# A change to a kernel

A Trainium2 kernel in raw Bass. Each change is traced through the code before it is run; then its result is given, and at the end why.

## The inputs

From the reference program:

~~~python
kernel_name = 'mk_prb_d1_jaxref_r4_92fa31'
~~~

The reference program's inputs, by name, type and shape:

~~~text
L0_attn_x: float32 [2, 1024, 512]
L0_attn_Wq: float32 [512, 512]
L0_attn_Wk: float32 [512, 512]
L0_attn_Wv: float32 [512, 512]
L0_attn_Wo: float32 [512, 512]
L0_ffn_router_weight: float32 [8, 512]
L0_ffn_e_score_correction_bias: float32 [8]
L0_ffn_gate_w: float32 [8, 352, 512]
L0_ffn_up_w: float32 [8, 352, 512]
L0_ffn_down_w: float32 [8, 512, 352]
L0_ffn_shared_gate_w: float32 [704, 512]
L0_ffn_shared_up_w: float32 [704, 512]
L0_ffn_shared_down_w: float32 [512, 704]
~~~

## The kernel

This version passes the check below. Parts that the changes do not touch are left out, as marked.

~~~python
import concourse.bass as bass
from concourse import mybir
from contextlib import ExitStack
F32 = mybir.dt.float32
F32R = mybir.dt.float32r
BF16 = mybir.dt.bfloat16
I32 = mybir.dt.int32
ALU = mybir.AluOpType
ACT = mybir.ActivationFunctionType
AX = mybir.AxisListType
B, S, D = 2, 1024, 512
T = B * S
H, DK = 16, 32
P = 128
NT = T // P
KC = D // P
TBW = 512
NTB = T // TBW
E, F = 8, 352
NSH = 2
NST = (2 * T + E * (P - 1)) // P
NSLOT = NST * P
FCH = [(0, 128), (128, 128), (256, 96)]
NORM_SLOTS, YS = 4, 4
FIRST_AT = [1, 6, 11]
ROW_SLOTS, GS = 8, 4
# ... lines 27 to 29 left out
MASKED = -1e30
def wait(eng, sem, value):
    if not (isinstance(value, int) and value <= 0):
        eng.wait_ge(sem, value)
def pipeline(eng, count, unroll, stages, back=0):
    deepest = max(lag for lag, _ in stages)
    first = max(1, -(-(deepest + back) // unroll))
    last = count // unroll
    def step(i, c):
        for lag, stage in stages:
            turn, at = divmod(c - lag, unroll)
            if isinstance(i, int):
                if 0 <= unroll * (i + turn) + at < count:
                    stage(i + turn, at)
            else:
                stage(i + turn, at)
    for i in range(min(first, last)):
        for c in range(unroll):
            step(i, c)
    if last > first:
        with eng.Fori(first, last) as i:
            for c in range(unroll):
                step(i, c)
    for c in range(count - unroll * last + deepest):
        step(last + c // unroll, c % unroll)
def moe_attention_kernel(nc, x, wqk, wv, wo, router, bias, gate, up, down, sgate, sup, sdown, out):
# ... lines 56 to 59 left out
    xn_dram = nc.dram_tensor("xn_rows", [T + P, D], F32, kind="Internal").ap()
    slots_dram = nc.dram_tensor("slots", [NSLOT, 2], F32, kind="Internal").ap()
    xt_dram = nc.dram_tensor("xt_blocks", [NTB, P, 2, KC, TBW], F32, kind="Internal").ap()
    with ExitStack() as ctx:
        ident = ctx.enter_context(nc.sbuf_tensor("ident", [P, P], F32))
        slot_of = ctx.enter_context(nc.sbuf_tensor("slot_of", [P, NT, 2], I32))
        entry = ctx.enter_context(nc.sbuf_tensor("entry", [P, NT, 2, 2], F32))
# ... lines 67 to 72 stand in the diff
            return [ctx.enter_context(nc.semaphore(f"{name}{k}")) for k in range(n)]
# ... lines 74 to 76 left out
        qk_stored = counters("qk_stored", 2)
        (xt_stored,) = counters("xt_stored", 1)
        y_stored = counters("y_stored", YS)
        rows = ctx.enter_context(nc.sbuf_tensor("rows", [P, ROW_SLOTS], I32))
        rows_ready, experts_ready = counters("routed_input", 2)
# ... lines 82 to 84 left out
        with ExitStack() as shared_ctx:
# ... lines 86 to 89 left out
            chosen, weight, earlier_of = [
                shared_ctx.enter_context(nc.sbuf_tensor(name, [P, NT, E], F32))
                for name in ("chosen", "weight", "earlier_of")]
            count_of = shared_ctx.enter_context(nc.sbuf_tensor("count_of", [P, 1, E], F32))
            with nc.sbuf_tensor("xt_hi", [P, KC, T], F32R) as xt_hi, \
                    nc.sbuf_tensor("xt_lo", [P, KC, T], F32R) as xt_lo:
# ... lines 96 to 100 left out
            attend_phase(nc, x, ident, qk_hi, qk_lo, v_dram, row_dram, xt_dram, shared_w, sgate,
                         sup, sdown, chosen, weight, earlier_of, count_of, slot_of, entry,
                         slot_table, expert_of, slots_dram, out, work, qk_stored, xt_stored)
# ... lines 104 to 112 stand in the diff
    def sbuf(name, shape, dt=F32):
        return ctx.enter_context(nc.sbuf_tensor(name, shape, dt))
    def psum(name, shape):
        return ctx.enter_context(nc.psum_tensor(name, shape, F32))
    def sem(name):
        return ctx.enter_context(nc.semaphore(name))
# ... lines 119 to 124 left out
    at = len(FCH) * e
# ... lines 126 to 128 left out
def norm_phase(nc, x, wv, xt_hi, xt_lo, ident, v_dram, xn_dram, out, work, v_stored,
               xn_stored, zeros_stored, router, r_hi, r_lo, passed):
    with ExitStack() as ctx:
        sbuf, psum, sem = allocator(nc, ctx)
        U = NORM_SLOTS
# ... lines 134 to 145 left out
        r_raw = sbuf("r_raw", [P, KC, E])
# ... lines 147 to 156 left out
        wv_hi_ready = sem("wv_hi_ready")
        wv_lo_ready = sem("wv_lo_ready")
# ... lines 159 to 167 left out
        hi_ready = sem("hi_ready")
        lo_ready = sem("lo_ready")
        v_done = sem("v_done")
        r_loaded = sem("r_loaded")
        r_hi_ready = sem("r_hi_ready")
        r_lo_ready = sem("r_lo_ready")
        v_hi_ready = sem("v_hi_ready")
        v_lo_ready = sem("v_lo_ready")
        zeros_ready = sem("zeros_ready")
        with nc.Block() as block:
# ... lines 178 to 209 left out
            def _(dve):
# ... lines 211 to 255 left out
                def split_wv(i, c):
                    if isinstance(i, int) and i == 0 and c == 0:
                        dve.wait_ge(wv_hi_ready, 1)
                        nc.vector.tensor_tensor(wv_lo[:, :, :], wv_raw[:, :, :],
                                                wv_hi[:, :, :].bitcast(F32),
                                                ALU.subtract).then_inc(wv_lo_ready, 1)
                pipeline(dve, NT, U, [
                    (1, invert), (0, statistics), (1, scale), (2, lo), (0, mean_and_variance),
                    (2, split_wv), (4, v_lo), (0, add_eps), (2, save_lo)], back=U)
                dve.wait_ge(r_hi_ready, 1)
                nc.vector.tensor_tensor(r_lo[:, :, :], r_raw[:, :, :], r_hi[:, :, :].bitcast(F32),
                                        ALU.subtract).then_inc(r_lo_ready, 1)
            @block.scalar
            def _(act):
                def split_wv(i, c):
                    if isinstance(i, int) and i == 0 and c == 0:
                        act.wait_ge(wv_loaded, 16)
                        nc.scalar.activation(wv_hi[:, :, :], wv_raw[:, :, :],
                                             ACT.Copy).then_inc(wv_hi_ready, 1)
# ... lines 275 to 290 left out
                def v_hi(i, c):
# ... lines 292 to 294 left out
                    nc.scalar.activation(v_stage[:, c, :, 0:DK],
                                         ps_v[c][:, :].rearrange("p (h d) -> p h d", h=H),
                                         ACT.Copy).then_inc(v_hi_ready, 1)
                pipeline(act, NT, U, [(0, root), (1, hi), (1, split_wv), (1, save_hi), (3, v_hi)])
                act.wait_ge(r_loaded, 16)
                nc.scalar.activation(r_hi[:, :, :], r_raw[:, :, :], ACT.Copy).then_inc(r_hi_ready, 1)
            @block.tensor
            def _(pe):
                pe.wait_ge(ident_ready, 1)
                def transpose(i, c):
# ... lines 305 to 327 left out
def project_phase(nc, wqk, r_hi, r_lo, bias, xt_hi, xt_lo, ident, chosen, weight, earlier_of, count_of,
                  shared_w, sgate, sup, sdown, qk_hi, qk_lo, work, norm_stored, zeros_stored,
                  qk_stored, xt_dram, xt_stored):
    with ExitStack() as ctx:
        sbuf, psum, sem = allocator(nc, ctx)
        U = 2
        CH = 2 * D // P
# ... lines 335 to 343 left out
        sd_raw = sbuf("sd_raw", [P, len(FCH), D])
        bias_b = sbuf("bias_b", [P, 1, E])
        score = sbuf("score", [P, NT, E])
# ... lines 347 to 354 left out
        earlier = sbuf("earlier", [P, P], BF16)
# ... lines 356 to 362 left out
        stored = qk_stored
# ... lines 364 to 372 left out
        q_lo_ready = sem("q_lo_ready")
        routing = sem("routing")
        weighing = sem("weighing")
        shared_loaded = sem("shared_loaded")
        shared_hi_ready = sem("shared_hi_ready")
        shared_lo_ready = sem("shared_lo_ready")
        ones_ready = sem("ones_ready")
        earlier_ready = sem("earlier_ready")
        chosen_ready = sem("chosen_ready")
        ranks_done = sem("ranks_done")
        with nc.Block() as block:
            @block.sync
# ... lines 385 to 440 left out
            def _(pe):
# ... lines 442 to 468 left out
                        last.then_inc(q_done, 1)
                def ranks(i, c):
                    if isinstance(i, int) and i == 2 and c == 1:
                        pe.wait_ge(chosen_ready, 1)
                        pe.wait_ge(earlier_ready, 1)
                        nc.tensor.matmul(ps_rank[:, :, :], earlier[:, :], chosen_bf[:, :, :], start=True,
                                         stop=False)
                        for t in range(NT - 1):
                            later = NT - 1 - t
# ... lines 478 to 486 left out
            def _(pool):
                nc.gpsimd.memset(ones[:, :], 1.0).then_inc(ones_ready, 1)
                pool.wait_ge(ones_ready, 1)
                nc.gpsimd.affine_select(out=earlier[:, :], in_=ones[:, :], compare_op=ALU.is_gt,
                                        fill=0.0, base=0, pattern=[[1, P]],
                                        channel_multiplier=-1).then_inc(earlier_ready, 1)
                steps = [0]
                def then(instruction):
                    steps[0] += 1
# ... lines 496 to 524 left out
                pool.wait_ge(shared_loaded, 64)
                w = FCH[-1][1]
                for n, (raw, (hi, lo)) in enumerate(zip((sg_raw, su_raw), shared_w)):
                    nc.gpsimd.tensor_copy(hi[:, :, :], raw[:, :, :]).then_inc(shared_hi_ready, 1)
                    pool.wait_ge(shared_hi_ready, n + 1)
                    nc.gpsimd.tensor_tensor(lo[:, :, :], raw[:, :, :], hi[:, :, :].bitcast(F32),
                                            ALU.subtract).then_inc(shared_lo_ready, 1)
                hi, lo = shared_w[2]
                for n, part in ((2, (slice(0, P), slice(0, 2))), (3, (slice(0, w), slice(2, 3)))):
                    at = (*part, slice(0, D))
                    nc.gpsimd.tensor_copy(hi[at], sd_raw[at]).then_inc(shared_hi_ready, 1)
                    pool.wait_ge(shared_hi_ready, n + 1)
                    nc.gpsimd.tensor_tensor(lo[at], sd_raw[at], hi[at].bitcast(F32),
                                            ALU.subtract).then_inc(shared_lo_ready, 1)
            @block.vector
            def _(dve):
                def split(i, c):
                    t = U * i + c
                    wait(dve, w_hi_ready, t + 1)
                    nc.vector.tensor_tensor(w_lo[:, c], w_raw[:, c], w_hi[:, c].bitcast(F32),
                                            ALU.subtract).then_inc(w_lo_ready, 1)
# ... lines 546 to 592 left out
def attend_phase(nc, x, ident, q_hi, q_lo, v_dram, row_dram, xt_dram, shared_w, sgate, sup, sdown,
                 chosen, weight, earlier_of, count_of, slot_of, entry, slot_table, expert_of,
                 slots_dram, out, attended, qk_stored, xt_stored):
    HS = 4
    NB = 12
    HEADS = B * H
    STEPS = HEADS * NB
    QT = S // P
    ROWS = 3 * DK
    VW = 2 * DK + 2
    BLOCKS = [(0, 0), (0, 2), (0, 1), (0, 3),
              (1, 0), (1, 6), (1, 1), (1, 5), (1, 2), (1, 7), (1, 3), (1, 4)]
    PIECES = [(t, k0, min(TBW, P * (t + 1) - k0)) for t, k0 in (
        (6, 0), (5, 0), (6, TBW), (7, 0), (7, TBW), (2, 0), (4, 0), (3, 0), (1, 0), (0, 0),
        (4, TBW), (5, TBW))]
# ... lines 608 to 615 stand in the diff
# ... lines 616 to 618 left out
    DIAGONAL = [n for n, (qb, kt) in enumerate(BLOCKS) if kt >= 4 * qb]
    def span(n):
        qb, kt = BLOCKS[n]
        first = max(0, (kt - 4 * qb) * P)
        return first, TBW - first
    def count(of, s):
        return len(of) * (s // NB) + sum(n <= s % NB for n in of)
    NF = len(FCH)
# ... lines 627 to 631 left out
    def step_cost(s):
# ... lines 633 to 642 stand in the diff
            cost += 270
        return cost
# ... lines 645 to 668 left out
    with ExitStack() as ctx:
        sbuf, psum, sem = allocator(nc, ctx)
        qs = sbuf("qs", [P, HS, S], F32R)
        ks = sbuf("ks", [P, HS, S], F32R)
# ... lines 673 to 681 stand in the diff
        o_copy = sbuf("o_copy", [VW, 2, TBW])
        o_part = sbuf("o_part", [P, 4, DK])
        o_sum = sbuf("o_sum", [P, 4, DK])
        o_inv = sbuf("o_inv", [P, 4, 1])
# ... lines 686 to 691 left out
        hid = sbuf("hid", [P, TBW])
# ... lines 693 to 702 left out
        started = sbuf("started", [P, NST, E])
        slot = sbuf("slot", [P, NT, E])
# ... lines 705 to 711 stand in the diff
        ps_o = psum("ps_o", [P, TBW])
        ps_x = psum("ps_x", [P, TBW])
        ps_ot = ps_x[:, 0:4 * VW].rearrange("p (q w) -> p q w", q=4)
# ... lines 715 to 719 left out
# ... lines 720 to 725 stand in the diff
# ... lines 726 to 732 left out
        pv_done = sem("pv_done")
        o_copied = sem("o_copied")
        o_turned = sem("o_turned")
        part_ready = sem("part_ready")
        sum_ready = sem("sum_ready")
        inv_ready = sem("inv_ready")
        o_ready = sem("o_ready")
        xt_loaded = sem("xt_loaded")
        gate_done = sem("gate_done")
# ... lines 742 to 747 left out
        y_done = sem("y_done")
# ... lines 749 to 755 left out
        d_hi_ready = sem("d_hi_ready")
        d_lo_ready = sem("d_lo_ready")
# ... lines 758 to 767 left out
        with nc.Block() as block:
            @block.sync
            def _(sp):
# ... lines 771 to 776 stand in the diff
                        sp.dma_start(qs[at, c, :].bitcast(F32), q_src[h * DK:(h + 1) * DK, cols]
# ... lines 778 to 805 left out
                def load_gate_up(k):
                    f0, w = FCH[k]
                    wait(sp, gu_lo_ready, 2 * k)
                    for n, src in enumerate((sgate, sup)):
                        sp.dma_start(gu_raw[:, n, :, 0:w], src[1, :, :, f0:f0 + w]
                                     ).then_inc(gu_raw_loaded, 16)
# ... lines 812 to 819 stand in the diff
                    if g == 1:
                        sp.wait_ge(table_padded, 1)
                        sp.dma_start(slots_dram.rearrange("(j p) a -> p j a", p=P),
                                     slot_table[:, :, :]).then_inc(pads_stored, 16)
# ... lines 824 to 840 left out
            def _(pool):
# ... lines 842 to 958 left out
                nc.gpsimd.memset(scratch, 0.0).then_inc(consts_zeroed, 1)
                pool.wait_ge(consts_zeroed, 1)
                nc.gpsimd.affine_select(out=scratch, in_=scratch, compare_op=ALU.is_ge,
                                        fill=MASKED, base=0, pattern=[[1, P]],
                                        channel_multiplier=-1).then_inc(consts_zeroed, 1)
# ... lines 964 to 969 stand in the diff
                    if n in LO_POOL:
                        first, w = span(n)
# ... lines 972 to 987 left out
            def _(act):
# ... lines 989 to 1041 left out
                def split_shared(s):
# ... lines 1043 to 1049 left out
                    for k in DOWN_SPLIT_AT.get(s, ()):
                        f0, w = FCH[k]
                        act.wait_ge(y_done, 4 * (LAST + 1))
                        act.wait_ge(d_raw_loaded, 16 * (k + 1))
# ... lines 1054 to 1060 stand in the diff
                    gate_tanh(s)
# ... lines 1062 to 1064 left out
            def _(dve):
                def maximum(s):
                    g, c = s // NB, s // NB % HS
                    t, k0, w = PIECES[s % NB]
# ... lines 1069 to 1077 stand in the diff
                                                maxima[:, c, QT:QT + 4],
                                                ALU.max).then_inc(max_ready, 1)
                def lo(s):
# ... lines 1081 to 1089 left out
                def normalize(s):
# ... lines 1091 to 1097 left out
                    wait(dve, o_ready, o)
                    if o == 0:
                        for stored in qk_stored:
                            dve.wait_ge(stored, 32 * (2 * D // P // len(qk_stored)))
                    nc.vector.reciprocal(o_inv[:, :, :], ps_ot[:, :, 2 * DK:2 * DK + 1]).then_inc(inv_ready, 1)
                    nc.vector.tensor_copy(o_part[:, :, :], ps_ot[:, :, DK:2 * DK]).then_inc(part_ready, 1)
                    dve.wait_ge(part_ready, o + 1)
                    nc.vector.tensor_tensor(o_sum[:, :, :], ps_ot[:, :, 0:DK], o_part[:, :, :],
                                            ALU.add).then_inc(sum_ready, 1)
                    dve.wait_ge(inv_ready, o + 1)
                    dve.wait_ge(sum_ready, o + 1)
                    tiles = slice(b * QT + 4 * half, b * QT + 4 * half + 4)
                    nc.vector.tensor_tensor(attended[:, tiles, h * DK:(h + 1) * DK], o_sum[:, :, :],
                                            o_inv[:, :, :].broadcast_to([P, 4, DK]),
                                            ALU.mult).then_inc(o_ready, 1)
                def gate(s):
# ... lines 1114 to 1143 left out
                def split_shared(s):
# ... lines 1145 to 1151 left out
                    for k in DOWN_SPLIT_AT.get(s - 1, ()):
                        f0, w = FCH[k]
                        dve.wait_ge(d_hi_ready, k + 1)
                        nc.vector.tensor_tensor(sd_lo[0:w, k, :], d_raw[0:w, k, :],
                                                sd_hi[0:w, k, :].bitcast(F32),
                                                ALU.subtract).then_inc(d_lo_ready, 1)
# ... lines 1158 to 1170 stand in the diff
                turned = {"rows": 0, "outputs": 0}
                def maximum(s):
                    g, c = s // NB, s // NB % HS
                    t, k0, w = PIECES[s % NB]
# ... lines 1175 to 1187 stand in the diff
                    g, c = s // NB, s // NB % HS
# ... lines 1189 to 1287 left out
                def shared(s):
                    for f in range(FILLED[s], FILLED[s + 1]):
                        unit, m = divmod(f, PER_UNIT)
                        if m < UP_END[-1]:
                            gate_or_up(unit, m)
                        else:
# ... lines 1294 to 1304 stand in the diff
              slot_table, rows, rows_ready, xn_dram, gathered, passed, expert_loaded):
    with ExitStack() as ctx:
        sbuf, psum, sem = allocator(nc, ctx)
        U = YS
        R = 2
# ... lines 1310 to 1316 left out
        ps_y = [psum(f"ps_ay{n}", [P, D]) for n in range(R)]
# ... lines 1318 to 1325 left out
        y_done = sem("a_y_done")
        added = sem("a_added")
        with nc.Block() as block:
# ... lines 1329 to 1400 left out
            def _(pe):
# ... lines 1402 to 1409 left out
                def multiply(i, c):
# ... lines 1411 to 1414 left out
                    for k in range(KC):
                        if isinstance(i, int) and i == 0 and c == 0:
                            pe.wait_ge(wo_lo_ready, k + 1)
                        for a, b in ((a_hi, wo_hi), (a_hi, wo_lo), (a_lo, wo_hi)):
                            last = nc.tensor.matmul(ps_y[c % R][:, :], a[:, c % R, k, :], b[:, k, :],
                                                    start=(n == 0), stop=(n == 3 * KC - 1))
# ... lines 1421 to 1427 stand in the diff
        U = ROW_SLOTS
        R = GS
        NF = len(FCH)
        xg = work[:, 0:R, :]
        y = work[:, R:2 * R, :]
        X = 2
# ... lines 1434 to 1443 stand in the diff
        ps_g = [psum(f"ps_rg{n}", [P, TBW]) for n in range(2)]
        ps_u = [psum(f"ps_ru{n}", [P, TBW]) for n in range(2)]
        ps_h = psum("ps_ht", [P, NF, P])
        ps_y = [psum(f"ps_ry{n}", [P, D]) for n in range(2)]
# ... lines 1448 to 1452 left out
        w_used = sem("rw_used")
# ... lines 1454 to 1460 stand in the diff
        def expert(eng, j):
# ... lines 1462 to 1467 stand in the diff
                for e in range(E):
                    sp.wait_ge(expert_loaded[e % len(FIRST_AT)], 64 * (e // len(FIRST_AT) + 1))
                    sp.sem_inc(experts_ready, 1)
# ... lines 1471 to 1474 left out
            def _(pool):
# ... lines 1476 to 1485 left out
                def scatter(i, c):
                    j = U * i + c
                    if isinstance(j, int) and j == 0:
                        for n in range(YS):
                            pool.wait_ge(y_stored[n], 16 * (NT // YS))
                    wait(pool, scattered, 16 * j)
                    wait(pool, y_ready, j + 1)
                    pool.sem_inc(passed, 1)
# ... lines 1494 to 1500 stand in the diff
                def turn_x(i, c):
                    j = U * i + c
                    wait(act, x_turned, j + 1)
                    wait(act, w_used, KC * (j - X + 1))
# ... lines 1505 to 1518 left out
                def gate_unit(i, c):
                    j = U * i + c
                    wait(act, w_used, KC * (j + 1))
# ... lines 1522 to 1529 stand in the diff
# ... lines 1530 to 1536 left out
                def hidden(i, c):
                    j = U * i + c
                    wait(dve, silu_ready, j + 1)
                    wait(dve, h_turned, j - HR + 1)
                    nc.vector.tensor_tensor(hid[:, c % HR, :], ps_u[c % 2][:, 0:F], silu[:, c % HR, :],
# ... lines 1542 to 1552 stand in the diff
                    wait(dve, scattered, 16 * (j - R + 1))
                    nc.vector.tensor_scalar(y[:, c % R, :], ps_y[c % 2][:, :],
# ... lines 1555 to 1561 left out
                def weights_lo(i, c, ks):
                    j = U * i + c
                    e = expert(dve, j)
                    for k in ks:
                        wait(dve, w_hi_ready, KC * j + k + 1)
                        nc.vector.tensor_tensor(w_lo[:, k, :], chunk(e, k),
                                                w_hi[:, k, :].bitcast(F32),
                                                ALU.subtract).then_inc(w_lo_ready, 1)
                def first_chunks(i, c):
# ... lines 1571 to 1578 stand in the diff
                    j = U * i + c
                    wait(pe, gathered[c % R], 16 * (U // R * i + c // R + 1))
# ... lines 1581 to 1585 left out
                def gate_up(i, c):
# ... lines 1587 to 1589 left out
                    for k in range(KC):
                        wait(pe, w_lo_ready, KC * j + k + 1)
                        for n, ps in enumerate((ps_g, ps_u)):
                            for a, b in ((xg_hi, w_hi), (xg_hi, w_lo), (xg_lo, w_hi)):
                                last = nc.tensor.matmul(
                                    ps[c % 2][:, 0:F], a[:, c % X, k, :], b[:, k, n * F:(n + 1) * F],
                                    start=(k == 0 and a is xg_hi and b is w_hi),
                                    stop=(k == KC - 1 and a is xg_lo))
                        last.then_inc(w_used, 1)
# ... lines 1599 to 1620 stand in the diff
# ... lines 1621 to 1659 left out
~~~

## The check

Each version is built for the chip and then run in the instruction-level simulator with its race detector on. The run must end, and the outputs must be finite and agree with the reference within bounds. A version can fail by a data race, a semaphore race, a deadlock, NaN or inf, wrong values, a read of memory that it has not written, or a refusal by the build. The simulator fills memory that was never written with NaN and refuses most reads of bytes that still belong to an earlier tile.

## Change 1, to the kernel above

~~~diff
--- before.py
+++ after.py
@@ -67,6 +67,7 @@
         slot_table = ctx.enter_context(nc.sbuf_tensor("slot_table", [P, NST, 2], F32))
         expert_of = ctx.enter_context(nc.sbuf_tensor("expert_of", [P, NST], I32))
         work = ctx.enter_context(nc.sbuf_tensor("work", [P, NT, D], F32))
+        work_at = nc.sbuf_base - NT * D * 4
         r_hi = ctx.enter_context(nc.sbuf_tensor("r_hi", [P, KC, E], F32R))
         r_lo = ctx.enter_context(nc.sbuf_tensor("r_lo", [P, KC, E], F32R))
         def counters(name, n):
@@ -104,9 +105,10 @@
         with nc.sbuf_tensor("gu_sb", [P, E * KC, 2 * F], F32) as gu_sb, \
                 nc.sbuf_tensor("d_sb", [P, E * len(FCH), D], F32) as d_sb, \
                 nc.sbuf_tensor("y_tile", [P, YS, D], F32) as y_tile:
+            y_at = nc.sbuf_base - YS * D * 4
             out_phase(nc, wo, gate, up, down, ident, work, gu_sb, d_sb, out, y_tile, y_stored,
                       slot_table, rows, rows_ready, xn_dram, gathered, passed, expert_loaded)
-            routed_phase(nc, gate, up, down, ident, gu_sb, d_sb, slot_table, expert_of, xn_dram,
+            routed_phase(nc, work_at, y_at, gate, up, down, ident, gu_sb, d_sb, slot_table, expert_of, xn_dram,
                          work, out, y_stored, rows, rows_ready, gathered, passed, expert_loaded,
                          experts_ready)
 def allocator(nc, ctx):
@@ -608,8 +610,8 @@
     AHEAD = 2 * NB
     LO_DVE = [4, 8]
     LO_POOL = [n for n in range(NB) if n not in LO_DVE]
-    EXP, HI, LO, VALUE = AHEAD + 1, AHEAD + 2, AHEAD + 3, AHEAD + 7
-    COPY, TURN, NORM = VALUE, VALUE + 2, VALUE + 3
+    EXP, HI, LO, VALUE = AHEAD, AHEAD + 1, AHEAD + 2, AHEAD + 6
+    COPY, TURN, NORM = VALUE + 1, VALUE + 2, VALUE + 3
     ROW = NB + 2
     DEEPEST = NORM
     ALL = STEPS + DEEPEST + 8
@@ -633,10 +635,10 @@
         cost = 0.0
         if s < STEPS:
             t, k0, w = PIECES[s % NB]
-            cost += w / 2.25 + (40 if k0 + w == P * (t + 1) else 0)
+            cost += w / 2.25
         if 0 <= s - AHEAD < STEPS:
             n = (s - AHEAD) % NB
-            cost += span(n)[1] / 2.25 + (40 if n in DIAGONAL else 0)
+            cost += span(n)[1] / 2.25 + (60 if n in DIAGONAL else 0)
         if 0 <= s - VALUE < STEPS:
             cost += 2 * span((s - VALUE) % NB)[1] / 2.25
         if 0 <= s - TURN < STEPS and (s - TURN) % NB in ENDS:
@@ -673,9 +675,11 @@
         vs = sbuf("vs", [P, HS, QT, VW], F32R)
         late = sbuf("late", [P, P], F32R)
         eye = sbuf("eye", [P, P], F32R)
+        causal = sbuf("causal", [P, TBW])
         maxima = sbuf("maxima", [P, HS, QT + 4])
         row_stage = sbuf("row_stage", [QT, HS, P], F32R)
         NP, NPH, NPL = 4, 6, 5
+        NM = 2
         prob = sbuf("prob", [P, NP, TBW])
         prob_hi = sbuf("prob_hi", [P, NPH, TBW], F32R)
         prob_lo = sbuf("prob_lo", [P, NPL, TBW], F32R)
@@ -705,7 +709,6 @@
         pick = sbuf("pick", [P, NT, E])
         before = sbuf("before", [P, NT, E])
         slot_ab = sbuf("slot_ab", [P, NT, 2])
-        NM = 2
         ps_m = [psum(f"ps_m{n}", [P, TBW]) for n in range(NM)]
         NS = 2
         ps_s = [psum(f"ps_s{n}", [P, TBW]) for n in range(NS)]
@@ -720,6 +723,7 @@
         row_loaded = [sem(f"row_loaded{n}") for n in range(2)]
         consts_ready = sem("consts_ready")
         consts_zeroed = sem("consts_zeroed")
+        causal_ready = sem("causal_ready")
         m_done = sem("m_done")
         m_read = sem("m_read")
         max_ready = sem("max_ready")
@@ -771,6 +775,10 @@
                 def load_head(g):
                     c, h, b = g % HS, g // B, g % B
                     wait(sp, s_done, NB * (g - HS + 1))
+                    if g % (B * P // DK) == 0:
+                        for chunk in (h * DK // P, (D + h * DK) // P):
+                            n = len(qk_stored)
+                            sp.wait_ge(qk_stored[chunk % n], 32 * (chunk // n + 1))
                     cols = slice(b * S, (b + 1) * S)
                     for n, (q_src, k_src) in enumerate(((q_hi, q_hi), (q_hi, q_lo), (q_lo, q_hi))):
                         at = slice(n * DK, (n + 1) * DK)
@@ -812,8 +820,6 @@
                 def load_shared_down(k):
                     f0, w = FCH[k]
                     sp.dma_start(d_raw[0:w, k, :], sdown[1, f0:f0 + w, :]).then_inc(d_raw_loaded, 16)
-                for stored in qk_stored:
-                    sp.wait_ge(stored, 32 * (2 * D // P // len(qk_stored)))
                 for g in range(HEADS + 4):
                     if g < HEADS:
                         load_head(g)
@@ -964,6 +970,12 @@
                 pool.wait_ge(consts_zeroed, 2)
                 nc.gpsimd.tensor_copy(late[:, :], scratch).then_inc(consts_ready, 1)
                 nc.gpsimd.tensor_copy(eye[:, :], ident[:, :]).then_inc(consts_ready, 1)
+                nc.gpsimd.memset(causal[:, :], 0.0).then_inc(consts_zeroed, 1)
+                pool.wait_ge(consts_zeroed, 3)
+                nc.gpsimd.affine_select(out=causal[:, TBW - P:], in_=causal[:, TBW - P:],
+                                        compare_op=ALU.is_ge, fill=MASKED, base=0,
+                                        pattern=[[-1, P]], channel_multiplier=1
+                                        ).then_inc(causal_ready, 1)
                 placing_steps = place()
                 def lo(s):
                     n = s % NB
@@ -1054,7 +1066,7 @@
                         nc.scalar.activation(sd_hi[0:w, k, :], d_raw[0:w, k, :],
                                              ACT.Copy).then_inc(d_hi_ready, 1)
                 for s in range(ALL):
-                    for lag, stage in ((EXP, exp), (ROW + 1, row), (COPY, copy_o), (HI, hi),
+                    for lag, stage in ((COPY, copy_o), (EXP, exp), (ROW + 1, row), (HI, hi),
                                        (ROW + 6, load_row)):
                         if 0 <= s - lag < STEPS:
                             stage(s - lag)
@@ -1069,9 +1081,15 @@
                     dve.wait_ge(m_done, s + 1)
                     if s % NB == 0:
                         wait(dve, row_turned, g - HS + 1)
-                    at = t if k0 + w == P * (t + 1) else QT + t - 4
-                    nc.vector.reduce_max(maxima[:, c, at:at + 1], ps_m[s % NM][:, 0:w],
-                                         AX.X).then_inc(m_read, 1)
+                    if s == 0:
+                        dve.wait_ge(causal_ready, 1)
+                    if k0 + w == P * (t + 1):
+                        nc.vector.tensor_tensor_reduce(
+                            ps_m[s % NM][:, 0:w], ps_m[s % NM][:, 0:w], causal[:, TBW - w:], 1.0, MASKED,
+                            ALU.add, ALU.max, maxima[:, c, t:t + 1]).then_inc(m_read, 1)
+                    else:
+                        nc.vector.reduce_max(maxima[:, c, QT + t - 4:QT + t - 3],
+                                             ps_m[s % NM][:, 0:w], AX.X).then_inc(m_read, 1)
                     if s % NB == NB - 1:
                         dve.wait_ge(m_read, s + 1)
                         nc.vector.tensor_tensor(maxima[:, c, 4:QT], maxima[:, c, 4:QT],
@@ -1158,13 +1176,13 @@
                 nc.vector.memset(ks[ROWS:ROWS + 1, :, :].bitcast(F32), 1.0).then_inc(consts_ready, 1)
                 nc.vector.memset(vs[:, :, :, 2 * DK:].bitcast(F32), 1.0).then_inc(consts_ready, 1)
                 for s in range(ALL):
-                    for lag, stage in ((NORM, normalize), (0, maximum), (LO, lo)):
-                        if 0 <= s - lag < STEPS:
-                            stage(s - lag)
                     gate(s)
                     hidden(s)
                     hidden_lo(s)
                     add(s)
+                    for lag, stage in ((NORM, normalize), (0, maximum), (LO, lo)):
+                        if 0 <= s - lag < STEPS:
+                            stage(s - lag)
                     split_shared(s)
             @block.tensor
             def _(pe):
@@ -1175,13 +1193,9 @@
                     if s % NB == 0:
                         pe.wait_ge(head_loaded[c], 96 * (g // HS + 1))
                     wait(pe, m_read, s - NM + 1)
-                    diagonal = k0 + w == P * (t + 1)
-                    last = nc.tensor.matmul(ps_m[s % NM][:, 0:w], qs[0:ROWS, c, t * P:(t + 1) * P],
-                                            ks[0:ROWS, c, k0:k0 + w], start=True, stop=not diagonal)
-                    if diagonal:
-                        last = nc.tensor.matmul(ps_m[s % NM][:, w - P:w], late[:, :], eye[:, :],
-                                                start=False, stop=True)
-                    last.then_inc(m_done, 1)
+                    nc.tensor.matmul(ps_m[s % NM][:, 0:w], qs[0:ROWS, c, t * P:(t + 1) * P],
+                                     ks[0:ROWS, c, k0:k0 + w], start=True, stop=True
+                                     ).then_inc(m_done, 1)
                 def turn_row(s):
                     if s % NB != 0:
                         return
@@ -1294,11 +1308,11 @@
                             down(unit, m - UP_END[-1])
                 pe.wait_ge(consts_ready, 4)
                 for s in range(ALL):
-                    for lag, stage in ((0, maximum), (AHEAD, score)):
+                    for lag, stage in ((AHEAD, score), (VALUE, value)):
                         if 0 <= s - lag < STEPS:
                             stage(s - lag)
                     shared(s)
-                    for lag, stage in ((TURN, turn_o), (VALUE, value), (ROW, turn_row)):
+                    for lag, stage in ((TURN, turn_o), (0, maximum), (ROW, turn_row)):
                         if 0 <= s - lag < STEPS:
                             stage(s - lag)
 def out_phase(nc, wo, gate, up, down, ident, attended, gu_sb, d_sb, out, y_tile, y_stored,
@@ -1421,7 +1435,7 @@
                             n += 1
                     last.then_inc(y_done, 1)
                 pipeline(pe, NT, U, [(0, turn), (1, multiply)])
-def routed_phase(nc, gate, up, down, ident, gu_sb, d_sb, slot_table, expert_of, xn_dram, work, out,
+def routed_phase(nc, work_at, y_at, gate, up, down, ident, gu_sb, d_sb, slot_table, expert_of, xn_dram, work, out,
                  y_stored, rows, rows_ready, gathered, passed, expert_loaded, experts_ready):
     with ExitStack() as ctx:
         sbuf, psum, sem = allocator(nc, ctx)
@@ -1434,10 +1448,17 @@
         xg_hi = sbuf("xg_hi", [P, X, KC, P], F32R)
         xg_lo = sbuf("xg_lo", [P, X, KC, P], F32R)
         HR = 2
-        units = work[:, 3 * R:4 * R, :].rearrange("p a d -> p (a d)")
-        silu, hid = [units[:, n * HR * F:(n + 1) * HR * F].rearrange("p (u f) -> p u f", u=HR)
+        free = work_at + 2 * R * D * 4
+        hid_t_hi, hid_t_lo = [
+            nc.alloc_sbuf_tensor_at(f"hid_t{n}", [P, NF, P], F32R, offset=free + n * NF * P * 4)
+            for n in range(2)]
+        free += 2 * NF * P * 4
+        d_hi = nc.alloc_sbuf_tensor_at("rd_hi", [P, NF, D], F32R, offset=free)
+        d_lo = nc.alloc_sbuf_tensor_at("rd_lo", [P, NF, D], F32R, offset=y_at)
+        free += NF * D * 4
+        silu, hid = [nc.alloc_sbuf_tensor_at(f"units{n}", [P, HR, F], F32, offset=free + n * HR * F * 4)
                      for n in range(2)]
-        hid_t = work[:, 2 * R:2 * R + HR, 0:NF * P].rearrange("p u (k t) -> p u k t", k=NF)
+        assert free + 2 * HR * F * 4 <= work_at + NT * D * 4
         w_hi = sbuf("rw_hi", [P, KC, 2 * F], F32R)
         w_lo = sbuf("rw_lo", [P, KC, 2 * F], F32R)
         ps_t = psum("ps_xt", [P, KC, P])
@@ -1454,7 +1475,12 @@
         silu_ready = sem("rsilu_ready")
         hid_ready = sem("rhid_ready")
         h_turned = sem("h_turned")
-        h_ready = sem("h_ready")
+        h_hi_ready = sem("h_hi_ready")
+        h_lo_ready = sem("h_lo_ready")
+        d_hi_ready = sem("rd_hi_ready")
+        d_lo_ready = sem("rd_lo_ready")
+        d_last_ready = sem("rd_last_ready")
+        d_used = sem("rd_used")
         y_done = sem("ry_done")
         y_ready = sem("y_ready")
         scattered = sem("scattered")
@@ -1462,6 +1488,8 @@
             return eng.value_load(expert_of[0:1, bass.ds(j, 1)], min_val=0, max_val=E - 1)
         def chunk(e, k):
             return gu_sb[:, bass.ds(e * KC + k, 1), :].rearrange("p a f -> p (a f)")
+        def down_chunk(e, k):
+            return d_sb[0:FCH[k][1], bass.ds(e * NF + k, 1), :].rearrange("p a d -> p (a d)")
         with nc.Block() as block:
             @block.sync
             def _(sp):
@@ -1494,7 +1522,15 @@
                     nc.gpsimd.indirect_dma_start(
                         out, bass.IndirectOffsetOnAxis(rows[:, c:c + 1], 0), y[:, c % R, :], None,
                         compute_op=ALU.add).then_inc(scattered, 16)
-                pipeline(pool, NST, U, [(0, gather), (3, scatter)])
+                def down_lo(i, c):
+                    j = U * i + c
+                    e = expert(pool, j)
+                    for k in range(NF - 1):
+                        wait(pool, d_hi_ready, NF * j + k + 1)
+                        nc.gpsimd.tensor_tensor(d_lo[:, k, :], down_chunk(e, k),
+                                                d_hi[:, k, :].bitcast(F32),
+                                                ALU.subtract).then_inc(d_lo_ready, 1)
+                pipeline(pool, NST, U, [(0, gather), (2, down_lo), (3, scatter)])
                 pool.wait_ge(scattered, 16 * NST)
             @block.scalar
             def _(act):
@@ -1522,8 +1558,30 @@
                     wait(act, hid_ready, j - HR + 1)
                     nc.scalar.activation(silu[:, c % HR, :], ps_g[c % 2][:, 0:F], ACT.Silu
                                          ).then_inc(silu_ready, 1)
-                pipeline(act, NST, U, [(0, turn_x), (0, first_chunks), (1, gate_unit), (0, last_chunk)],
-                         back=R)
+                def turn_h(i, c):
+                    j = U * i + c
+                    w = FCH[-1][1]
+                    wait(act, h_turned, j + 1)
+                    wait(act, y_done, j)
+                    nc.scalar.activation(hid_t_hi[:, 0:2, :], ps_h[:, 0:2, :],
+                                         ACT.Copy).then_inc(h_hi_ready, 1)
+                    nc.scalar.activation(hid_t_hi[0:w, 2, :], ps_h[0:w, 2, :],
+                                         ACT.Copy).then_inc(h_hi_ready, 1)
+                def down_hi(i, c):
+                    j = U * i + c
+                    e = expert(act, j)
+                    act.wait_ge(experts_ready, e + 1)
+                    for k, (f0, w) in enumerate(FCH):
+                        if k < NF - 1:
+                            wait(act, d_used, (NF - 1) * (j - 1) + k + 1)
+                        else:
+                            wait(act, y_done, j)
+                        nc.scalar.activation(d_hi[0:w, k, :], down_chunk(e, k),
+                                             ACT.Copy).then_inc(d_hi_ready, 1)
+                for n in range(YS):
+                    act.wait_ge(y_stored[n], 16 * (NT // YS))
+                pipeline(act, NST, U, [(2, turn_h), (2, down_hi), (0, turn_x), (0, first_chunks),
+                                       (1, gate_unit), (0, last_chunk)], back=R)
             @block.vector
             def _(dve):
                 def row_numbers(i, c):
@@ -1542,11 +1600,20 @@
                                             ALU.mult).then_inc(hid_ready, 1)
                 def turn_h(i, c):
                     j = U * i + c
-                    wait(dve, h_turned, j + 1)
-                    wait(dve, y_done, j - HR + 1)
-                    nc.vector.tensor_copy(hid_t[:, c % HR, 0:2, :], ps_h[:, 0:2, :]).then_inc(h_ready, 1)
                     w = FCH[-1][1]
-                    nc.vector.tensor_copy(hid_t[0:w, c % HR, 2, :], ps_h[0:w, 2, :]).then_inc(h_ready, 1)
+                    for n, (rows_of, ks) in enumerate(((P, slice(0, 2)), (w, slice(2, 3)))):
+                        wait(dve, h_hi_ready, 2 * j + n + 1)
+                        nc.vector.tensor_tensor(hid_t_lo[0:rows_of, ks, :], ps_h[0:rows_of, ks, :],
+                                                hid_t_hi[0:rows_of, ks, :].bitcast(F32),
+                                                ALU.subtract).then_inc(h_lo_ready, 1)
+                def last_down_lo(i, c):
+                    j = U * i + c
+                    e = expert(dve, j)
+                    w = FCH[-1][1]
+                    wait(dve, d_hi_ready, NF * (j + 1))
+                    nc.vector.tensor_tensor(d_lo[0:w, NF - 1, :], down_chunk(e, NF - 1),
+                                            d_hi[0:w, NF - 1, :].bitcast(F32),
+                                            ALU.subtract).then_inc(d_last_ready, 1)
                 def weigh(i, c):
                     j = U * i + c
                     wait(dve, y_done, j + 1)
@@ -1571,8 +1638,9 @@
                     weights_lo(i, c, range(KC - 1))
                 def last_chunk(i, c):
                     weights_lo(i, c, [KC - 1])
-                pipeline(dve, NST, U, [(0, row_numbers), (4, turn_h), (2, x_lo), (2, first_chunks),
-                                       (3, hidden), (2, last_chunk), (4, weigh)], back=U)
+                pipeline(dve, NST, U, [(0, row_numbers), (4, turn_h), (4, last_down_lo), (2, x_lo),
+                                       (2, first_chunks), (3, hidden), (2, last_chunk),
+                                       (4, weigh)], back=U)
             @block.tensor
             def _(pe):
                 def turn_x(i, c):
@@ -1599,22 +1667,27 @@
                 def turn_h(i, c):
                     j = U * i + c
                     wait(pe, hid_ready, j + 1)
-                    wait(pe, h_ready, 2 * j)
+                    wait(pe, h_lo_ready, 2 * j)
                     for k, (f0, w) in enumerate(FCH):
                         last = nc.tensor.transpose(ps_h[0:w, k, :], hid[:, c % HR, f0:f0 + w], ident[:, :])
                     last.then_inc(h_turned, 1)
                 def down(i, c):
                     j = U * i + c
-                    e = expert(pe, j)
-                    pe.wait_ge(experts_ready, e + 1)
-                    wait(pe, h_ready, 2 * (j + 1))
+                    wait(pe, h_lo_ready, 2 * (j + 1))
                     wait(pe, y_ready, j - 1)
                     for k, (f0, w) in enumerate(FCH):
-                        last = nc.tensor.matmul(
-                            ps_y[c % 2][:, :], hid_t[0:w, c % HR, k, :],
-                            d_sb[0:w, bass.ds(e * NF + k, 1), :].rearrange("p a d -> p (a d)"),
-                            start=(k == 0), stop=(k == NF - 1))
-                    last.then_inc(y_done, 1)
+                        if k < NF - 1:
+                            wait(pe, d_lo_ready, (NF - 1) * j + k + 1)
+                        else:
+                            wait(pe, d_last_ready, j + 1)
+                        for a, b in ((hid_t_hi, d_hi), (hid_t_hi, d_lo), (hid_t_lo, d_hi)):
+                            last = nc.tensor.matmul(ps_y[c % 2][:, :], a[0:w, k, :], b[0:w, k, :],
+                                                    start=(k == 0 and a is hid_t_hi and b is d_hi),
+                                                    stop=(k == NF - 1 and a is hid_t_lo))
+                        if k == NF - 1:
+                            last.then_inc(y_done, 1)
+                        else:
+                            last.then_inc(d_used, 1)
                 pipeline(pe, NST, U, [(2, turn_h), (0, turn_x), (1, gate_up), (2, down)], back=R)
 def kernel(L0_attn_x, L0_attn_Wq, L0_attn_Wk, L0_attn_Wv, L0_attn_Wo, L0_ffn_router_weight,
            L0_ffn_e_score_correction_bias, L0_ffn_gate_w, L0_ffn_up_w, L0_ffn_down_w,
~~~

### Trace

1. Hunks in order.
- `work_at = nc.sbuf_base - NT * D * 4` and `y_at` record byte offsets of `work` (32,768 B) and `y_tile` (8,192 B). Both reach `routed_phase`.
- Lags: `EXP, HI, LO, VALUE` become 24, 25, 26, 30, and `COPY, TURN, NORM` become 31, 32, 33.
- `step_cost` changes, which moves `FILLED`.
- New `causal` [P,512], semaphore `causal_ready`; `NM` moves up.
- `load_head` waits on `qk_stored` per chunk, and the blanket wait is removed.
- Pool builds `causal`.
- ACT, DVE and PE attend loops are reordered.
- Maximum uses `tensor_tensor_reduce` in place on `ps_m`; PE drops the mask matmul there.
- Routed phase: `hid_t_hi/lo`, `d_hi/lo`, `silu`, `hid` are placed at offsets; split stages on ACT, Pool and DVE; six semaphores; three matmuls per `down` chunk.

2. Addresses. 2·R·D·4 = 16,384. The two `hid_t` take 3,072 (to 19,456), `d_hi` 6,144 (to 25,600), and `silu`/`hid` 2·2·2·352·4/2 = 5,632 (to 31,232). The assert holds, since 31,232 ≤ 32,768. `xg` and `y` end at 16,384, so nothing overlaps. `d_lo` is 6,144 of the 8,192 in `y_tile`. Both offsets are taken directly after the tensor is entered; that `sbuf_base` is then its end is builder behaviour.

3. Does a write hit `work` or `y_tile` while the output phase still uses them? ACT first runs `act.wait_ge(y_stored[n], 16 * (NT // YS))`, 64 on each of four, so every y store has landed. A stored y tile implies its attended tile was consumed. Pool's first `d_lo` write waits `d_hi_ready` ≥ 1, which ACT raises afterwards; DVE's `last_down_lo` waits 3; DVE's `hid` write waits `silu_ready`. All new placed tensors are behind that wait.

4. Single-buffered `d_hi`. For j=0 the waits are -1, 0 and 0, all skipped. For j=1: `d_used` ≥ 1, ≥ 2, then `y_done` ≥ 1. PE raises `d_used` twice and `y_done` once per tile, giving 2(j-1)+k+1. For j=38: 75, 76, and `y_done` 38. PE had waited `d_lo_ready` or `d_last_ready`, so Pool and DVE had also read the old `d_hi`. `d_lo` is rewritten only after the new `d_hi_ready`, hence after PE's reads. The Trainium skill's TensorE page has matmuls complete in program order, so the increment on the third matmul covers the first two.

5. `hid_t`. ACT waits `h_turned` j+1 and `y_done` j, writes hi in two pieces; DVE waits 2j+1 and 2j+2, writes lo; PE `down` waits 2(j+1). The next transposes wait `h_lo_ready` 2j, which includes both readers of `ps_h`. Chunk 2 is written and read on rows 0:96 only, so no stale rows are read.

6. Can ACT and DVE touch `ps_h` together? After the first increment, DVE subtracts `ps_h[:, 0:2, :]` while ACT may still copy `ps_h[0:w, 2, :]`. `ps_h` is 3·128·4 = 1,536 B, one bank, and quadrants 0-2 are shared. The Trainium skill's PSUM page counts even two reads by different engines on one bank and quadrant as a collision. No semaphore separates these two. The bytes differ and both are reads; as a memory race there is none. Whether the check's bank rule covers read against read is not shown, so this stays an open risk.

7. Routed cycles. At ACT step j, `turn_h(j-2)` needs PE `turn_h(j-2)`, which needs DVE `hidden(j-2)` at DVE step j+1. That step needs `x_lo(j-1)`, weights j-1 and silu j-2, all from ACT step j-1 or earlier. `down_hi(j-2)` needs `y_done` j-2, from `down(j-3)`: DVE step j+1 and Pool step j-1 feed it. Pool's `scatter(j)` at step j+3 follows `down_lo(j+1)`, which needs `hidden(j+1)` at DVE step j+4. That stands before `weigh(j)` in the same step, so the chain goes forward. Tail: NST = 39, four unrolled bodies of 8 and the remainder under `0 <= ... < count`. Symbolic trips start at i=1, j ≥ 6, where all wait values are positive.

8. Head loads. `g % 8 == 0`; g=0 needs chunks 0 and 4: sem 0 ≥ 32 and ≥ 96. g=8 needs chunks 1 and 5: sem 1 ≥ 32, ≥ 96. g=24 needs 3 and 7: 64, 128. The old total, 32·8/2 = 128, agrees. Four heads by two batches share a chunk, so each load is covered. Could chunk 6 fill the count of 96 early? That depends on the project phase's staging reuse, whose lines are left out; with U=2 and two semaphores, reuse of a slot would order it. Staging in `work` remains guarded by the full wait in `normalize` at `o == 0`.

9. Mask. The `affine_select` keeps p-j ≥ 0 in the last 128 columns; `causal[:, TBW - w:]` has width w and ends on the diagonal block. Query row p may see key j ≤ p, so this is right. Pool waits `consts_zeroed` 3 before the in-place select, and DVE waits `causal_ready` at s=0. The operands are one PSUM input and one SBUF input, with a 4-byte PSUM output: legal by the skill's PSUM page. PE reuses `ps_m` at s only after `m_read` s-1. -1e30 plus a score stays finite. `late`/`eye` are still produced and `consts_ready` still gets its increments.

10. Attend reorder. Exp(s-24) and score(s-24) share a step; score waits on ps_s use two steps back. Hi-to-value distance is 5 steps in both versions, so 6 hi slots still fit. A value end at n=3: step 33; copy on ACT at step 34, first in its loop, needing only PE step 33; the next value at step 34 waits on it. `turn_o` at 35, normalize at 36. PE maximum(s) needs DVE s-2. DVE's earlier `gate`..`add` depend on PE `shared` filling, whose exact indices are left out; PE `shared(s)` now precedes `maximum(s)`, consistent with that. No printed cycle.

11. `causal` adds 2,048 B to a total that cannot be formed.

12. Weighing: ordering and counts close. The riskiest new access is `d_lo` written over `y_tile`, closed by ACT's `y_stored` waits through `d_hi_ready`. The remaining doubt is the unsynchronised read pair on the `ps_h` bank, then unseen filling indices. A pass is the likelier forecast.

Verdict before the run: it passes the check (chance of passing: 66 in 100).

### Result

The version failed with a data race.

~~~text
PsumBankConflict: PSUM bank conflict (core 0): DVE READ(ps_ht) and the earlier Activation READ(ps_ht) both use PSUM bank 5, partitions 0-31, and nothing orders them: the earlier instruction is Activation instruction #1129 and engine DVE is only synchronized with Activation instructions through #1128.
Prior Instruction I-15050 : ACT Activation out=[dt.float32r@hid_t0_13799_set+256:[[384, 96], [1, 128]]] in=[dt.float32@ps_ht_set+256:[[384, 96], [1, 128]], 0, 1, 0] func=ActivationFunctionType.Copy  update:S[h_hi_ready]++1
Current Instruction I-17925 : DVE TensorTensor wait:S[h_hi_ready]>=1 out=[dt.float32r@hid_t1_13800_set:[[384, 128], [1, 256]]] in=[dt.float32@ps_ht_set:[[384, 128], [1, 256]], dt.float32@hid_t0_13799_set:[[384, 128], [1, 256]]] op=AluOpType.subtract  update:S[h_lo_ready]++1
~~~

## Trying a fix

Step 6 found this. Activation #1129 is the `ps_h[0:w, 2, :]` copy at offset +256; the DVE subtract of chunks 0 and 1 waits `h_hi_ready` >= 1, covering only #1128. Both read bank 5, partitions 0-31. DVE must wait for both copies, count 2 * (j + 1).

~~~diff
--- before.py
+++ after.py
@@ -1603,5 +1603,5 @@
                     w = FCH[-1][1]
                     for n, (rows_of, ks) in enumerate(((P, slice(0, 2)), (w, slice(2, 3)))):
-                        wait(dve, h_hi_ready, 2 * j + n + 1)
+                        wait(dve, h_hi_ready, 2 * (j + 1))
                         nc.vector.tensor_tensor(hid_t_lo[0:rows_of, ks, :], ps_h[0:rows_of, ks, :],
                                                 hid_t_hi[0:rows_of, ks, :].bitcast(F32),
~~~

Both DVE subtracts now follow both Activation reads of `ps_h`. The next Activation reads already follow `h_lo_ready` through the PE transposes. Activation issues its two copies without needing DVE between them, so the higher count adds no cycle, and no space is added. What remains is a second fault that the first hid, in the later routed stages or in lines left out. Chance of passing: 83 in 100.

The patched version stopped with an error in the simulator.

~~~text
RuntimeError: Attempt to wait on semaphore #152 rd_lo_ready but uncleared and last updated by zeros_ready
~~~

### A second try, on top of the first

The first fault is gone and another shows. `rd_lo_ready` got semaphore #152, which `zeros_ready` of the norm phase had used and left uncleared. Likely freed numbers return only after fresh ones run out, and the old version just fitted. Change 1 adds `causal_ready` and replaces `h_ready` by six, net six more. Counting on, `h_hi_ready`, `h_lo_ready` and `rd_hi_ready` take the last three places and `rd_lo_ready` is first past them; five follow it. The repair must save six. Increments of one engine's compute instructions in fixed order can share a counter: ACT five per tile, DVE three, PE four (`h_turned`, `d_used` twice, `y_done`), saving four; `causal_ready` joins `consts_zeroed`, and `earlier_ready` joins `ones_ready`. Sharing mends every later name too, where renumbering one would not.

~~~diff
--- before.py
+++ after.py
@@ -380,5 +380,4 @@
         shared_lo_ready = sem("shared_lo_ready")
         ones_ready = sem("ones_ready")
-        earlier_ready = sem("earlier_ready")
         chosen_ready = sem("chosen_ready")
         ranks_done = sem("ranks_done")
@@ -473,5 +472,5 @@
                     if isinstance(i, int) and i == 2 and c == 1:
                         pe.wait_ge(chosen_ready, 1)
-                        pe.wait_ge(earlier_ready, 1)
+                        pe.wait_ge(ones_ready, 2)
                         nc.tensor.matmul(ps_rank[:, :, :], earlier[:, :], chosen_bf[:, :, :], start=True,
                                          stop=False)
@@ -492,5 +491,5 @@
                 nc.gpsimd.affine_select(out=earlier[:, :], in_=ones[:, :], compare_op=ALU.is_gt,
                                         fill=0.0, base=0, pattern=[[1, P]],
-                                        channel_multiplier=-1).then_inc(earlier_ready, 1)
+                                        channel_multiplier=-1).then_inc(ones_ready, 1)
                 steps = [0]
                 def then(instruction):
@@ -724,5 +723,4 @@
         consts_ready = sem("consts_ready")
         consts_zeroed = sem("consts_zeroed")
-        causal_ready = sem("causal_ready")
         m_done = sem("m_done")
         m_read = sem("m_read")
@@ -976,5 +974,5 @@
                                         compare_op=ALU.is_ge, fill=MASKED, base=0,
                                         pattern=[[-1, P]], channel_multiplier=1
-                                        ).then_inc(causal_ready, 1)
+                                        ).then_inc(consts_zeroed, 1)
                 placing_steps = place()
                 def lo(s):
@@ -1083,5 +1081,5 @@
                         wait(dve, row_turned, g - HS + 1)
                     if s == 0:
-                        dve.wait_ge(causal_ready, 1)
+                        dve.wait_ge(consts_zeroed, 4)
                     if k0 + w == P * (t + 1):
                         nc.vector.tensor_tensor_reduce(
@@ -1478,9 +1476,8 @@
         h_hi_ready = sem("h_hi_ready")
         h_lo_ready = sem("h_lo_ready")
-        d_hi_ready = sem("rd_hi_ready")
+        d_hi_ready = h_hi_ready
         d_lo_ready = sem("rd_lo_ready")
-        d_last_ready = sem("rd_last_ready")
-        d_used = sem("rd_used")
-        y_done = sem("ry_done")
+        d_last_ready = h_lo_ready
+        d_used = y_done = h_turned
         y_ready = sem("y_ready")
         scattered = sem("scattered")
@@ -1527,5 +1524,5 @@
                     e = expert(pool, j)
                     for k in range(NF - 1):
-                        wait(pool, d_hi_ready, NF * j + k + 1)
+                        wait(pool, d_hi_ready, 5 * j + k + 3)
                         nc.gpsimd.tensor_tensor(d_lo[:, k, :], down_chunk(e, k),
                                                 d_hi[:, k, :].bitcast(F32),
@@ -1562,6 +1559,5 @@
                     j = U * i + c
                     w = FCH[-1][1]
-                    wait(act, h_turned, j + 1)
-                    wait(act, y_done, j)
+                    wait(act, h_turned, 4 * j + 1)
                     nc.scalar.activation(hid_t_hi[:, 0:2, :], ps_h[:, 0:2, :],
                                          ACT.Copy).then_inc(h_hi_ready, 1)
@@ -1573,8 +1569,5 @@
                     act.wait_ge(experts_ready, e + 1)
                     for k, (f0, w) in enumerate(FCH):
-                        if k < NF - 1:
-                            wait(act, d_used, (NF - 1) * (j - 1) + k + 1)
-                        else:
-                            wait(act, y_done, j)
+                        wait(act, d_used, 4 * (j - 1) + k + 2)
                         nc.scalar.activation(d_hi[0:w, k, :], down_chunk(e, k),
                                              ACT.Copy).then_inc(d_hi_ready, 1)
@@ -1596,5 +1589,5 @@
                     j = U * i + c
                     wait(dve, silu_ready, j + 1)
-                    wait(dve, h_turned, j - HR + 1)
+                    wait(dve, h_turned, 4 * (j - HR) + 1)
                     nc.vector.tensor_tensor(hid[:, c % HR, :], ps_u[c % 2][:, 0:F], silu[:, c % HR, :],
                                             ALU.mult).then_inc(hid_ready, 1)
@@ -1603,5 +1596,5 @@
                     w = FCH[-1][1]
                     for n, (rows_of, ks) in enumerate(((P, slice(0, 2)), (w, slice(2, 3)))):
-                        wait(dve, h_hi_ready, 2 * (j + 1))
+                        wait(dve, h_hi_ready, 5 * j + 2)
                         nc.vector.tensor_tensor(hid_t_lo[0:rows_of, ks, :], ps_h[0:rows_of, ks, :],
                                                 hid_t_hi[0:rows_of, ks, :].bitcast(F32),
@@ -1611,5 +1604,5 @@
                     e = expert(dve, j)
                     w = FCH[-1][1]
-                    wait(dve, d_hi_ready, NF * (j + 1))
+                    wait(dve, d_hi_ready, 5 * (j + 1))
                     nc.vector.tensor_tensor(d_lo[0:w, NF - 1, :], down_chunk(e, NF - 1),
                                             d_hi[0:w, NF - 1, :].bitcast(F32),
@@ -1617,5 +1610,5 @@
                 def weigh(i, c):
                     j = U * i + c
-                    wait(dve, y_done, j + 1)
+                    wait(dve, y_done, 4 * (j + 1))
                     wait(dve, scattered, 16 * (j - R + 1))
                     nc.vector.tensor_scalar(y[:, c % R, :], ps_y[c % 2][:, :],
@@ -1668,5 +1661,5 @@
                     j = U * i + c
                     wait(pe, hid_ready, j + 1)
-                    wait(pe, h_lo_ready, 2 * j)
+                    wait(pe, h_lo_ready, 3 * j - 1)
                     for k, (f0, w) in enumerate(FCH):
                         last = nc.tensor.transpose(ps_h[0:w, k, :], hid[:, c % HR, f0:f0 + w], ident[:, :])
@@ -1674,5 +1667,5 @@
                 def down(i, c):
                     j = U * i + c
-                    wait(pe, h_lo_ready, 2 * (j + 1))
+                    wait(pe, h_lo_ready, 3 * j + 2)
                     wait(pe, y_ready, j - 1)
                     for k, (f0, w) in enumerate(FCH):
@@ -1680,5 +1673,5 @@
                             wait(pe, d_lo_ready, (NF - 1) * j + k + 1)
                         else:
-                            wait(pe, d_last_ready, j + 1)
+                            wait(pe, d_last_ready, 3 * (j + 1))
                         for a, b in ((hid_t_hi, d_hi), (hid_t_hi, d_lo), (hid_t_lo, d_hi)):
                             last = nc.tensor.matmul(ps_y[c % 2][:, :], a[0:w, k, :], b[0:w, k, :],
~~~

The semaphore total returns to that of the passing version, so no routed name should need a used number. Each shared counter is raised by one engine, in order within equal lags, so every new threshold names the same event as before; `h_turned` at 4 * j + 1 also implies tile j - 1 finished. The risks are a left-out wait on a merged name, and a later fault in the routed tail. Chance of passing: 80 in 100.

The patched version passed the check.

The runs confirm both cures: the bank conflict went after one changed wait, and the uncleared `rd_lo_ready` after the merges. The patched version was not run on a chip. The first DVE subtract gives up overlap with Activation's second copy. The reuse order, the exact fit before and the need for all six merges are likely, not proven; no merge was tested alone. That no left-out line waits on a merged name was assumed.

## Why change 1 failed

The Trainium skill's PSUM page decides the first fault: two engines on one bank and quadrant collide, reads and disjoint columns included. Before the change only DVE copied out of `ps_h`, and PE was held by `wait(pe, h_ready, 2 * j)`.

The second fault rests on another rule: a kernel may not wait, under a new name, on a semaphore number that an earlier phase left uncleared under another name. Semaphores are a limited space (the 256 on the core that the Trainium skill's overview gives, of which some are reserved), so names added in one phase can push later names onto used ones. Before the change, the shorter list evidently kept every wait off such numbers.

A chip would be at risk where the reads overlap: the PSUM page measured ScalarE-read with VectorE-read as raising an error on 20 of 20 executes, mostly with wrong data. A stale count that already reaches the threshold could let a wait pass early.

The trace in hindsight. Step 6 found the exact pair and cited the rule, then left it as "an open risk" because "Whether the check's bank rule covers read against read is not shown". To forecast a pass, the check had to be assumed narrower than the rule just cited. "as a memory race there is none" is true of the bytes but is the wrong test: bank and quadrant decide. Step 12's "ordering and counts close" contradicts step 6, and its "riskiest new access", `d_lo` over `y_tile`, is not what failed.

Step 1 lists `causal_ready` and six routed semaphores, and step 11 weighs SBUF space, but no step weighs the number of semaphores. The second fault most likely lay there: the message shows the reused number, and the run passed once the total was back.

Step 7 has a slip: "start at i=1, j ≥ 6" does not hold everywhere. With `back=U` and lag 4, DVE's loop starts at ceil(12/8) = 2, and Pool's scatter at lag 3 starts at j=5. The waits stay positive, so nothing follows from it.

To carry over. When a change splits a PSUM tile's evacuation between ScalarE and VectorE, check that every two accesses by different engines to one bank and quadrant are ordered, in either direction, even if both only read disjoint columns. When it adds semaphores, count them as a limited space too.
